# A change to a kernel

A Trainium2 kernel in raw Bass. Each change is traced through the code before it is run; then its result is given, and at the end why.

## The inputs

The reference program's inputs, by name, type and shape:

~~~text
x: float32 [6250, 256]
src: int32 [100000]
dst: int32 [100000]
edge_weight: float32 [100000]
L0_gnn_W0: float32 [256, 256]
L0_gnn_b0: float32 [256]
L0_gnn_g0: float32 [256]
L0_gnn_beta0: float32 [256]
L0_gnn_W1: float32 [256, 256]
L0_gnn_b1: float32 [256]
L0_gnn_g1: float32 [256]
L0_gnn_beta1: float32 [256]
L0_ffn_Wr: float32 [256, 8]
L0_ffn_br: float32 [8]
L0_ffn_ln_g: float32 [8, 256]
L0_ffn_ln_b: float32 [8, 256]
L0_ffn_W1: float32 [8, 256, 1024]
L0_ffn_b1: float32 [8, 1024]
L0_ffn_W2: float32 [8, 1024, 256]
L0_ffn_b2: float32 [8, 256]
L1_gnn_W_self: float32 [256, 256]
L1_gnn_b_self: float32 [256]
L1_gnn_W_msg: float32 [256, 256]
L1_gnn_b_msg: float32 [256]
L1_gnn_ln_gamma: float32 [256]
L1_gnn_ln_beta: float32 [256]
L1_ffn_attention_mask: float32 [8, 1, 1, 512]
L1_ffn_wr: float32 [256, 1]
L1_ffn_br: float32 [1]
L1_ffn_w1: float32 [256, 1024]
L1_ffn_b1: float32 [1024]
L1_ffn_w2: float32 [1024, 256]
L1_ffn_b2: float32 [256]
~~~

## The kernel

This version passes the check below. Parts that the changes do not touch are left out, as marked.

~~~python
from contextlib import ExitStack
import numpy as np
import concourse.bass as bass
from concourse import mybir
ALU = mybir.AluOpType
ACT = mybir.ActivationFunctionType
AX = mybir.AxisListType.X
F32 = mybir.dt.float32
BF16 = mybir.dt.bfloat16
F16 = mybir.dt.float16
U16 = mybir.dt.uint16
I32 = mybir.dt.int32
P = 128
N = 6250
D = 256
# ... lines 16 to 18 left out
NT = -(-N // P)
LAST = N - (NT - 1) * P
E = 100000
EC = 784
EROWS = E // EC
ETAIL = E - EROWS * EC
EU = 7
GROUPS = 4
SU = GROUPS * EU
HALF, QUARTERS = 4, 4
CH = EC
PLAN = HALF * QUARTERS
PIECES = -(-(E // P + NT) // (2 * PLAN)) * 2 * PLAN
QW = CH
# ... lines 33 to 40 stand in the diff
EVEN = EROWS // 16 * 16
KEYBITS = 13
# ... lines 43 to 45 left out
EX = 8
TOP = 2
FT = 256
MOE_TILES = (TOP * N + EX * (FT - 1)) // FT
KEEP = N // 2 - 1
MOD_TILES = -(-KEEP // FT)
MOD_COLS = MOD_TILES * FT // P
EPS = 1e-5
ROUNDS, WAYS = 4, 15
U = 7
# ... lines 56 to 63 stand in the diff
    def done(self, ins):
        ins.then_inc(self.sem, 1)
        self.n += 1
    def settle(self, but=0):
        self.eng.wait_ge(self.sem, self.base + self.n - but)
    def link(self, ins):
        self.done(ins)
        self.settle()
    def enter(self, i, per):
        self.start, self.per, self.base = self.n, per, i * per
    def leave(self, iterations):
        assert self.n - self.start == self.per, (self.n - self.start, self.per)
        self.n, self.base = self.start + iterations * self.per, 0
# ... lines 77 to 92 stand in the diff
    return dram[a * P:b * P, :].rearrange("(t p) d -> p t d", p=P)
class Program:
    def __init__(self, nc, ctx):
        self.nc, self.ctx, self.names, self.stage = nc, ctx, 0, ""
    def sb(self, name, shape, dt=F32, ctx=None):
        return (ctx or self.ctx).enter_context(self.nc.sbuf_tensor(self.stage + name, shape, dt))
    def ps(self, name, shape, ctx):
        return ctx.enter_context(self.nc.psum_tensor(self.stage + name, shape, F32))
    def sem(self, name, ctx):
        return self.nc.alloc_semaphore(self.stage + name)
def sort_edges_and_normalize(p, io, dram):
# ... lines 104 to 110 stand in the diff
        ones_row = p.plan[:, 0:MID // 2].bitcast(F16)
        pos = p.sb("pos", [P, EC], F32, ctx)
        pos_i = p.sb("pos_i", [P, EC], I32, ctx)
# ... lines 114 to 120 stand in the diff
        strip = p.sb("strip", [P, NT - 1 + TWICE], F16, ctx)
        chosen = p.sb("chosen", [TWICE, NT], F16, ctx)
# ... lines 123 to 125 left out
        fill = room[:, 0:2 * QW].bitcast(I32)
        zero = room[:, 2 * QW:2 * QW + 4 * D]
        wload = room[:, 2 * QW + 4 * D:2 * QW + 4 * D + 4 * KB * D].rearrange("p (k b d) -> p k b d", k=4, b=KB)
        xb = p.xb
        norm = RowNorm(p, ctx)
# ... lines 131 to 142 left out
        psw = [p.ps("psw", [P, 512], ctx), counted[:, 1, :]]
        s = lambda name: p.sem(name, ctx)
# ... lines 145 to 151 stand in the diff
            s("s_lane"), s("s_scaled"), s("s_hot"), s("s_placed"), s("s_whole"))
        s_seen, s_tools, s_mask, s_counted, s_full, s_excl, s_base, s_again, s_rank, s_pos = (
            s(n) for n in ("s_seen", "s_tools", "s_mask", "s_counted", "s_full", "s_excl", "s_base", "s_again", "s_rank",
                           "s_pos"))
        block = ctx.enter_context(nc.Block())
# ... lines 157 to 163 left out
        def _(pool):
# ... lines 165 to 179 left out
            nc.gpsimd.iota(p.part_no[:], [[0, 1]], base=0, channel_multiplier=1,
                           allow_small_or_imprecise_dtypes=True).then_inc(s_const, 1)
# ... lines 182 to 188 stand in the diff
                act.dma_start(wload[:, k, :, :], weights[k].rearrange("(b p) d -> p b d", p=P)).then_inc(s_wload, 16)
            for k in range(4):
# ... lines 191 to 196 left out
            with act.Fori(0, PLACED // U) as i:
                for j in range(U):
                    n = U * i + j
                    act.wait_ge(s_lane, n + 1)
                    for part, value in enumerate((edge_high, edge_low)):
                        nc.scalar.activation(hot[:, j, CH + part * P:CH + (part + 1) * P],
                                             hot[:, j, CH + 2 * P:CH + 3 * P], ACT.Copy,
                                             scale=value[:, bass.ds(n, 1)]).then_inc(s_scaled, 1)
            act.wait_ge(s_placed, U + PLACED + 2)
            nc.scalar.activation(p.edge_local[:, 0:CH].rearrange("p (b c) -> p b c", b=2),
                                 placed[0][:, :, 0:CH // 2], ACT.Copy, scale=float(LOW)).then_inc(s_whole, 1)
        @block.sync
        def _(sp):
            def load(out, source, sem):
                for a, b in ((0, EVEN), (EVEN, EROWS)):
                    sp.dma_start(out[a:b, :], source[a * EC:b * EC].rearrange("(p c) -> p c", c=EC)).then_inc(sem, 16)
                sp.dma_start(out[EROWS:EROWS + 1, 0:ETAIL],
                             source[EROWS * EC:E].rearrange("(a c) -> a c", a=1)).then_inc(sem, 16)
            sp.wait_ge(s_keyfill, 1)
            load(key[0], io["src"], s_keys0)
            sp.wait_ge(s_keyfill, 2)
            load(key[1], io["dst"], s_keys1)
            sp.wait_ge(s_keyfill, 3)
            load(weight, io["edge_weight"], s_keys1)
            sp.wait_ge(s_fill, 1)
            sp.dma_start(dram["table0"].rearrange("(p q) a -> p (q a)", p=P), fill[:, 0:QW]).then_inc(s_prefill, 16)
            sp.dma_start(dram["table1"].rearrange("(p q) a -> p (q a)", p=P), fill[:, :]).then_inc(s_prefill, 16)
            sp.wait_ge(s_xpad, 1)
            sp.dma_start(xb[:, 0:NT - 1, :], tiles(io["x"], 0, NT - 1)).then_inc(s_x, 16)
            sp.dma_start(xb[0:LAST, NT - 1, :], rows(io["x"], NT - 1, LAST)).then_inc(s_x, 16)
            sp.wait_ge(s_zero, 1)
            zeros = 0
            for name in ("moe_in", "moe_out"):
                flat = dram[name].rearrange("(g r) d -> g (r d)", r=4)
                total = flat.shape[0]
                first = 0 if name.endswith("in") else total - P // 4
                for g in range(first, total, P):
                    n = min(P, total - g)
                    sp.dma_start(flat[g:g + n, :], zero[0:n, :]).then_inc(s_zero, 16)
                    zeros += 1
            send_steps(sp, norm.made(), dram["xn"], xb, s_xnout)
            sp.wait_ge(s_xnout, 16 * STEPS)
# ... lines 239 to 246 left out
        def _(pe):
# ... lines 248 to 266 left out
            def rank(r):
                k, first, end, slots, order = runs[r]
                pe.wait_ge(s_base, k + 1)
                for t in range(NT):
# ... lines 271 to 274 left out
                    slot = slots[order[t % U]]
# ... lines 276 to 310 left out
        def _(dve):
            c = Chain(dve, s_dve)
            M = TWICE
            def count(k):
# ... lines 315 to 325 left out
                nc.vector.tensor_copy(full[0:M, :], running[0:M, EC - 1:EC]).then_inc(s_full, 1)
                dve.wait_ge(s_full, k + 1)
# ... lines 328 to 341 left out
            def rank(r):
                k, first, end, slots, order = runs[r]
# ... lines 344 to 351 left out
                with dve.Fori(0, STEPS) as i:
                    for u in range(U):
# ... lines 354 to 360 left out
                        nc.vector.copy_predicated(out, hit, slots[order[u]]).then_inc(s_pos, 1)
                dve.wait_ge(s_pos, 1 + NT * (r + 1))
            def places(part):
# ... lines 364 to 366 left out
            def address(k, part):
                nc.vector.scalar_tensor_tensor(out=addr[k][:, part], in0=lane[:, part], scalar=float(QW),
                                               in1=win_i[:, part], op0=ALU.mult, op1=ALU.add).then_inc(s_addr, 1)
            def tile_numbers(k):
# ... lines 371 to 374 left out
                c.link(nc.vector.tensor_copy(win[:], win_i[:]))
# ... lines 376 to 382 stand in the diff
            c.done(nc.vector.memset(p.ones[:], 1.0))
            c.done(nc.vector.memset(p.eps[:], EPS))
# ... lines 385 to 403 left out
            dve.wait_ge(s_keys0, 48)
# ... lines 405 to 411 stand in the diff
            address(0, part)
            rank(1)
            part = slice(SENT, EC)
# ... lines 415 to 417 left out
            c.link(nc.vector.tensor_single_scalar(pos_i[:, part], rec[0][:, part], LOWBITS, ALU.arith_shift_right))
            c.done(nc.vector.tensor_single_scalar(lane[:, part], rec[0][:, part], LOW - 1, ALU.bitwise_and))
            c.done(nc.vector.tensor_scalar(edge_high, pos_i[:, part], -float(NONE << (KEYBITS - LOWBITS)), None, ALU.add))
# ... lines 421 to 427 stand in the diff
            address(1, slice(0, EC))
            dve.wait_ge(s_const, 6)
            dve.wait_ge(s_x, 32)
            with dve.Fori(0, STEPS) as i:
                for u in range(U):
                    norm.take(flat(xb[:, bass.ds(U * i + u, 1), :]), U * i + u).then_inc(s_dve, 1)
# ... lines 434 to 452 left out
            dve.wait_ge(s_placed, U + PLACED + 1)
# ... lines 454 to 456 left out
            nc.vector.tensor_tensor(whole, whole, placed[1][:, :, 0:CH // 2], ALU.add).then_inc(s_whole, 1)
class RowNorm:
    def __init__(self, p, ctx):
        self.p = p
        tag = f"n{p.names}"
        p.names += 1
        self.stats = p.sb(tag + "stats", [P, NT, 6], F32, ctx)
        self.mean = p.sb(tag + "mean", [P, NT], F32, ctx)
        self.half = p.sb(tag + "half", [P, NT], F32, ctx)
        self.var = p.sb(tag + "var", [P, NT], F32, ctx)
        self.rstd = p.sb(tag + "rstd", [P, NT], F32, ctx)
        self.s_var = p.sem(tag + "s_var", ctx)
        self.s_std = p.sem(tag + "s_std", ctx)
        self.shift = p.sb(tag + "shift", [P, NT], F32, ctx)
        self.s_shift, self.s_by_dve, self.s_by_act = (p.sem(tag + x, ctx) for x in ("s_shift", "s_by_dve", "s_by_act"))
# ... lines 472 to 487 left out
    BY_DVE = 4
    def apply(self, dve, buf, out):
        v = self.p.nc.vector
        v.scalar_tensor_tensor(out=self.shift[:], in0=self.mean[:], scalar=-1.0, in1=self.rstd[:],
                               op0=ALU.mult, op1=ALU.mult).then_inc(self.s_shift, 1)
        with dve.Fori(0, STEPS) as i:
            for u in range(self.BY_DVE):
                t = bass.ds(U * i + u, 1)
                v.tensor_scalar(flat(out[:, t, :]), flat(buf[:, t, 0:D]), self.mean[:, t], self.rstd[:, t],
                                ALU.subtract, ALU.mult).then_inc(self.s_by_dve, 1)
    def apply_rest(self, act, buf, out):
        act.wait_ge(self.s_shift, 1)
        with act.Fori(0, STEPS) as i:
            for u in range(self.BY_DVE, U):
                t = bass.ds(U * i + u, 1)
                self.p.nc.scalar.activation(flat(out[:, t, :]), flat(buf[:, t, 0:D]), ACT.Identity,
                                            bias=self.shift[:, t], scale=self.rstd[:, t]).then_inc(self.s_by_act, 1)
# ... lines 505 to 509 left out
def flat(ap):
    return ap.rearrange("p a d -> p (a d)")
# ... lines 512 to 517 left out
class Binning:
    def __init__(self, p, ctx, bins, chunks):
# ... lines 520 to 572 left out
    def table(self, dve, c, k, row):
# ... lines 574 to 584 left out
def sum_over_edges(p, source, order, weighted, table, own=None):
    nc, v = p.nc, p.nc.vector
# ... lines 587 to 593 stand in the diff
        if weighted:
# ... lines 595 to 597 left out
        else:
# ... lines 599 to 614 stand in the diff
            s_put, s_flip, s_copied, s_own, s_taken, s_kept = (
# ... lines 616 to 618 left out
        if table is not None:
# ... lines 620 to 640 left out
            s_raw, s_dve, s_table, s_dense, s_ended, s_started, s_tiles, s_turned, s_kept_flip, s_low, s_high = (
# ... lines 642 to 646 left out
            parts = [(0, 512), (512, PIECES)]
            count_row = banks[1][0:1, PIECES - 512:PIECES - 512 + CH // EU]
        block = ctx.enter_context(nc.Block())
# ... lines 650 to 663 left out
        def _(sp):
            if table is not None:
                sp.dma_start(raw, table.rearrange("(p q) a -> p q a", p=P)).then_inc(s_raw, 16)
                sp.wait_ge(s_plan, 3)
            def step(i):
                _, used = nc.values_load_multi_w_load_instructions(
                    freed[:, bass.ds(GROUPS * i, GROUPS)], (mybir.EngineType.SP,), min_val=0, max_val=PIECES // HALF,
                    skip_runtime_bounds_check_because="the table counts groups of four pieces, from one up")
                for h in range(GROUPS):
                    if not (isinstance(i, int) and h < 2):
                        sp.wait_ge(s_sum, at_least_one(sp, used[h], PIECES // HALF))
                        sp.sem_inc(s_free, 1)
                    gate(sp, s_got[h], 16 * EU * i + 16 * EU, s_landed)
# ... lines 677 to 680 left out
        def _(act):
# ... lines 682 to 694 left out
            def step(i, owns):
                for h in range(GROUPS):
                    q = h // 2
                    if h % 2 == 0 and q < owns:
                        nc.scalar.activation(own_row[:, q, :], flat(p.xb[:, bass.ds(2 * i + q, 1), :]),
                                             ACT.Copy).then_inc(s_put, 1)
                    if q < owns:
                        if h % 2 == 0:
                            act.wait_ge(s_flip, 2 * i + q + 1)
                            nc.scalar.activation(own_flip[:, q, :], ps_flip[q][:, 0:D], ACT.Copy).then_inc(s_copied, 1)
                        else:
                            gate(act, s_own, 2 * i + q + 1, s_taken)
                            nc.scalar.activation(flat(p.xb[:, bass.ds(2 * i + q, 1), :]), ps_own[q][:, 0:D],
                                                 ACT.Copy).then_inc(s_kept, 1)
# ... lines 709 to 712 left out
        def _(pool):
            if not weighted:
# ... lines 715 to 734 stand in the diff
                pe.wait_ge(s_ended, 2)
                for half, (a, b) in enumerate(parts):
# ... lines 737 to 743 left out
                pe.wait_ge(s_dense, fields)
# ... lines 745 to 758 left out
                for b in range(BLOCKS):
                    first, end = BLOCK * b, BLOCK * b + reach[b]
# ... lines 761 to 772 left out
            pe.wait_ge(s_ready, 1)
            def step(i, owns):
                for k in range(PER):
# ... lines 776 to 783 left out
                    pe.wait_ge(s_landed, at_least_one(pe, need[k % QUARTERS], CH // EU))
                    pe.wait_ge(s_onehot, PER * i + k + 1)
# ... lines 786 to 809 left out
        def _(dve):
# ... lines 811 to 887 left out
            def build(k, c, built):
                out = onehot[:, k * HALF:(k + 1) * HALF, :]
                number = p.iota[:].unsqueeze(1).to_broadcast([P, HALF, P])
                local = p.edge_local[:, bass.ds(c, HALF)].unsqueeze(2).to_broadcast([P, HALF, P])
                ins = v.tensor_tensor(out, number, local, ALU.is_equal)
                if weighted:
                    ins.then_inc(s_built, 1)
                    dve.wait_ge(s_built, built)
                    weight = p.edge_weight[:, bass.ds(c, HALF)].unsqueeze(2).to_broadcast([P, HALF, P])
# ... lines 897 to 933 left out
class Project:
    def __init__(self, p, ctx, rhs, cols, put, take, then):
        self.p, self.rhs, self.cols, self.put, self.take, self.then = p, rhs, cols, put, take, then
        n = len(rhs)
        self.slots = p.sb("pr_rows", [P, U, n, D], F32, ctx)
        self.flip = p.sb("pr_flip", [P, U, n * D], F32, ctx)
        self.spare = p.sb("pr_spare", [P, 6], F32, ctx)
        self.ps_flip = [p.ps(f"pr_psflip{i}", [P, 512], ctx) for i in range(4)]
        self.ps_out = [p.ps(f"pr_psout{i}", [P, 512], ctx) for i in range(4)]
        self.s_put, self.s_flip, self.s_copied, self.s_out, self.s_taken = (
            p.sem(f"pr_{x}", ctx) for x in ("s_put", "s_flip", "s_copied", "s_out", "s_taken"))
# ... lines 945 to 1003 left out
    def act(self, act):
        nc, n = self.p.nc, len(self.rhs)
        for k in range(3):
            nc.scalar.activation(self.spare[:, 3 + k:4 + k], self.p.eps[:], ACT.Copy).then_inc(self.s_copied, 1)
        def tile(t, u, more):
            act.wait_ge(self.s_flip, t + 1)
# ... lines 1010 to 1059 stand in the diff
        deg = p.sb("g_deg", [P, NT], F32, ctx)
        norm, norm2 = RowNorm(p, ctx), RowNorm(p, ctx)
        def put(t, slots):
# ... lines 1063 to 1076 left out
        s_dve, s_scaled, s_active = s("s_dve"), s("s_scaled"), s("s_active")
        s_summed, s_centered, s_copy = s("s_summed"), s("s_centered"), s("s_copy")
        s_old = [s(f"s_old{u}") for u in range(U)]
        if scatters is not None:
            scatter = second_scatter(p, ctx)
        block = ctx.enter_context(nc.Block())
# ... lines 1083 to 1125 left out
        def _(pe):
            pr.pe(pe)
        @block.scalar
        def _(act):
            pr.act(act)
            norm.root(act)
            with act.Fori(0, STEPS) as i:
                for u in range(U):
                    act.wait_ge(s_scaled, U * i + u + 1)
                    out = flat(p.xb[:, bass.ds(U * i + u, 1), :]) if residual is None else active[:, u, :]
                    nc.scalar.activation(out, scaled[:, u, :], func).then_inc(s_active, 1)
            if residual is not None:
                norm2.root(act)
                norm2.apply_rest(act, p.acc, p.xb)
# ... lines 1140 to 1146 stand in the diff
                send_steps(sp, [(s_active, U)], copy, p.xb, s_copy)
                sp.wait_ge(s_copy, 16 * STEPS)
        else:
            @block.sync
            def _(sp):
                sp.wait_ge(pr.s_taken, NT + 3)
                for u in range(U):
                    sp.dma_start(old[:, u, :], rows(residual, u)).then_inc(s_old[u], 16)
                with sp.Fori(0, STEPS - 2) as i:
                    for u in range(U):
                        sp.wait_ge(s_summed, U * i + u + 1)
                        sp.dma_start(old[:, u, :], residual[bass.ds(P * (U * i + U + u), P), :]).then_inc(s_old[u], 16)
                for u in range(U):
                    t = U * (STEPS - 1) + u
                    n = LAST if t == NT - 1 else P
                    sp.wait_ge(s_summed, t - U + 1)
                    sp.dma_start(old[0:n, u, :], rows(residual, t, n)).then_inc(s_old[u], 16)
def route_to_experts(p):
    nc, v = p.nc, p.nc.vector
    with ExitStack() as outer:
        logits = p.sb("r_logits", [P, NT, EX], F32, outer)
        with ExitStack() as ctx:
# ... lines 1169 to 1175 left out
            s_dve = p.sem("r_s_dve", ctx)
            block = ctx.enter_context(nc.Block())
            @block.vector
            def _(dve):
                c = Chain(dve, s_dve)
                pr.dve(dve, c)
                p.norm_in.finish(dve, c)
            @block.tensor
            def _(pe):
                pr.pe(pe)
            @block.scalar
            def _(act):
                pr.act(act)
                p.norm_in.root(act)
        with ExitStack() as ctx:
# ... lines 1191 to 1193 left out
            first = p.sb("r_first", [P, NT], F32, ctx)
# ... lines 1195 to 1198 left out
            s_dve, s_gap, s_exp = (p.sem("r2_" + n, ctx) for n in ("s_dve", "s_gap", "s_exp"))
# ... lines 1200 to 1203 left out
            def _(pe):
                b.products(pe, 0, None, b.s_count)
            @block.scalar
            def _(act):
                act.wait_ge(s_gap, 1)
                nc.scalar.activation(gap[:], gap[:], ACT.Exp).then_inc(s_exp, 1)
            @block.vector
            def _(dve):
# ... lines 1212 to 1233 left out
                v.tensor_tensor(gap[:], top[1][:], top[0][:], ALU.subtract).then_inc(s_gap, 1)
# ... lines 1235 to 1251 left out
                c.link(v.tensor_tensor(p.tile_plan[0:1, 2:MOE_TILES, 1], p.tile_plan[0:1, 2:MOE_TILES, 0],
                                       p.tile_plan[0:1, 0:MOE_TILES - 2, 0], ALU.not_equal))
                dve.wait_ge(s_exp, 1)
                c.link(v.tensor_scalar(p.share[:, 0, :], gap[:], 1.0, None, ALU.add))
# ... lines 1256 to 1315 stand in the diff
                    t = U * i + u
                    x = flat(p.acc[:, bass.ds(t, 1), 0:D])
                    dve.wait_ge(s_got[u], 16 * choices * i + 16 * choices)
                    for k in range(choices - 1):
                        c.link(v.scalar_tensor_tensor(out=x, in0=got[:, u, k, :], scalar=share[:, k, bass.ds(t, 1)],
                                                      in1=x, op0=ALU.mult, op1=ALU.add))
                    k = choices - 1
# ... lines 1323 to 1329 stand in the diff
            norm.finish(dve, c)
            norm.apply(dve, p.acc, p.xb)
        @block.sync
        def _(sp):
            done_per = U * per_tile
            with sp.Fori(0, STEPS - 1) as i:
                sp.wait_ge(s_dve, done_per * i + done_per)
                sp.dma_start(sent[bass.ds(P * U * i, P * U), :].rearrange("(t p) d -> p t d", p=P),
                             p.acc[:, bass.ds(U * i, U), 0:D]).then_inc(s_sent, 16)
            sp.wait_ge(s_dve, done_per * STEPS)
            first = U * (STEPS - 1)
            sp.dma_start(tiles(sent, first, NT), p.acc[:, first:NT, 0:D]).then_inc(s_sent, 16)
            send_steps(sp, norm.made(), normed, p.xb, s_sent)
# ... lines 1343 to 1355 stand in the diff
            norm.apply_rest(act, p.acc, p.xb)
def ffn(p, source, result, count, weights, experts, func, scatters):
    nc, v = p.nc, p.nc.vector
    W1, W2, b1, b2 = weights
    with ExitStack() as ctx:
# ... lines 1361 to 1381 left out
        if scatters is not None:
            scatter = second_scatter(p, ctx)
        block = ctx.enter_context(nc.Block())
        pairs = (count - 4) // 2
# ... lines 1386 to 1507 left out
        def _(act):
            def tile(t, k, uses, left):
                if experts:
                    e = expert(act, t)
                for j in range(HB):
                    bias = flat(b1[:, bass.ds(e, 1), j:j + 1]) if experts else b1[:, j:j + 1]
                    if j % 2 == 0:
                        act.wait_ge(s_up, UPS * t + j // 2 + 1)
                    nc.scalar.activation(hT[:, k, j, :], ps_h[j // 2][:, j % 2, :], func, bias=bias).then_inc(s_act, 1)
            over_tiles(act, tile)
        @block.vector
        def _(dve):
# ... lines 1520 to 1533 left out
            def tile(t, k, uses, left):
# ... lines 1535 to 1541 left out
                for blk in range(2):
                    bias = flat(b2[:, bass.ds(e, 1), :]) if experts else b2[:]
                    v.tensor_tensor(y[:, k, blk, :], ps_y[k][:, blk, :], bias, ALU.add).then_inc(s_y, 1)
            over_tiles(dve, tile)
# ... lines 1546 to 1552 stand in the diff
        weight = p.share[:, 0, :]
        W1, W2, b1, b2 = weights
        w1, w2 = p.sb("f_w1", [P, KB, H], F32, outer), p.sb("f_w2", [P, HB, D], F32, outer)
        token, home, share = p.place_i[:, 0, 0:MOD_COLS], p.place_i[:, 1, 0:MOD_COLS], p.share[:, 1, 0:MOD_COLS]
        s_weights, s_base, s_kept = (p.sem("h_" + n, outer) for n in ("s_weights", "s_base", "s_kept"))
        with ExitStack() as ctx:
# ... lines 1559 to 1563 left out
            s_dve = p.sem("h_s_dve", ctx)
            block = ctx.enter_context(nc.Block())
            @block.vector
            def _(dve):
                pr.dve(dve, Chain(dve, s_dve))
            @block.tensor
            def _(pe):
                pr.pe(pe)
            @block.scalar
            def _(act):
                pr.act(act)
            @block.gpsimd
            def _(pool):
                for i in range(STEPS):
                    own = p.acc[:, U * i:U * i + U, 0:D]
                    nc.gpsimd.tensor_tensor(own, own, p.xb[:, U * i:U * i + U, :], ALU.add).then_inc(s_base, 1)
            @block.sync
            def _(sp):
                x_dram, base_dram = (pair.rearrange("(t p) (c d) -> c p t d", p=P, c=2)[c] for c in range(2))
                for i in range(STEPS):
                    t = slice(U * i, U * i + U)
                    sp.dma_start(x_dram[:, t, :], p.xb[:, t, :]).then_inc(s_kept, 16)
# ... lines 1586 to 1593 left out
                sp.dma_start(tiles(out, U * (STEPS - 1), NT - 1), p.acc[:, U * (STEPS - 1):NT - 1, 0:D]).then_inc(s_kept, 16)
                sp.dma_start(rows(out, NT - 1, LAST), p.acc[0:LAST, NT - 1, 0:D]).then_inc(s_kept, 16)
        with ExitStack() as ctx:
# ... lines 1597 to 1605 left out
            s_dve, s_n, s_sum, s_hot, s_found = (p.sem("h2_" + n, ctx) for n in ("s_dve", "s_n", "s_sum", "s_hot", "s_found"))
# ... lines 1607 to 1637 left out
            def _(sp):
                sp.wait_ge(s_weights, 32)
                sp.wait_ge(s_kept, 16 * (3 * STEPS + 1))
            @block.vector
            def _(dve):
# ... lines 1643 to 1668 left out
                def search(r, values, first):
                    c.link(v.memset(at, first))
                    for n in range(ROUNDS):
                        step = float((WAYS + 1) ** (ROUNDS - 1 - n))
# ... lines 1673 to 1740 left out
        with ExitStack() as ctx:
# ... lines 1742 to 1753 left out
            s_flip, s_xT, s_up, s_act, s_down, s_y, s_done, s_zero, s_sent = (
# ... lines 1755 to 1758 left out
            def _(pool):
                for t in range(MOD_TILES):
                    for blk in range(2):
                        pool.indirect_dma_start(held(t)[:, blk, :, :].rearrange("p k d -> p (k d)"), None, pair,
                                                bass.IndirectOffsetOnAxis(ap=token[:, 2 * t + blk:2 * t + blk + 1], axis=0)
                                                ).then_inc(s_x[t], 16)
                for t in range(MOD_TILES):
                    pool.wait_ge(s_done, 2 * t + 2)
                    for blk in range(2):
                        pool.indirect_dma_start(out, bass.IndirectOffsetOnAxis(ap=home[:, 2 * t + blk:2 * t + blk + 1], axis=0),
                                                held(t)[:, blk, 1, :], None, bounds_check=N - 1,
                                                oob_is_err=False).then_inc(s_sent, 16)
                pool.wait_ge(s_sent, 32 * MOD_TILES)
# ... lines 1772 to 1817 left out
            def _(act):
                for t in range(MOD_TILES):
                    for j in range(HB):
                        if j % 2 == 0:
                            act.wait_ge(s_up, UPS * t + j // 2 + 1)
                        nc.scalar.activation(hT[:, t % 2, j, :], ps_h[j // 2][:, j % 2, :], ACT.Gelu_apprx_tanh,
                                             bias=b1[:, j:j + 1]).then_inc(s_act, 1)
# ... lines 1825 to 1849 left out
def columns(ap):
    return ap.rearrange("(b p) -> p b", p=P)
def build(nc, io, out):
    dram = {name: nc.dram_tensor(name, shape, dt).ap() for name, shape, dt in (
        ("table0", (P * QW, 1), I32), ("table1", (P * QW, 2), I32), ("xn", (NT * P, D), F32),
        ("h1", (NT * P, D), F32), ("x2", (NT * P, D), F32),
        ("moe_in", (MOE_TILES * FT, D), F32), ("moe_out", (MOE_TILES * FT + P, D), F32),
        ("pair", (NT * P, 2 * D), F32))}
    with ExitStack() as ctx:
# ... lines 1859 to 1870 stand in the diff
        p.moe_b1, p.moe_b2, p.mod_b1 = p.sb("moe_b1", [P, EX, HB]), p.sb("moe_b2", [P, EX, D]), p.sb("mod_b1", [P, HB])
        row_params = {name: p.sb("row_" + name, [P, D]) for name in
# ... lines 1873 to 1877 left out
        p.norm_in, p.norm_out = RowNorm(p, ctx), RowNorm(p, ctx)
        p.table1 = dram["table1"]
# ... lines 1880 to 1889 left out
        for name, row in row_params.items():
# ... lines 1891 to 1894 left out
                make(p, *args)
# ... lines 1896 to 1909 stand in the diff
        stage("gnn2", gnn_dense, 3, False, None,
              row_params["L1_gnn_ln_gamma"], row_params["L1_gnn_ln_beta"], ACT.Gelu, dram["x2"], None, None)
        stage("half", modulate_half, dram["pair"], out,
              (io["L1_ffn_w1"], io["L1_ffn_w2"], p.mod_b1, row_params["L1_ffn_b2"][:]))
def kernel(**inputs):
# ... lines 1915 to 1917 left out
    arrays, io = {}, {}
    for name in INS:
        a = np.ascontiguousarray(inputs[name])
        arrays[f"in_{name}"] = a
        io[name] = nc.dram_tensor(f"in_{name}", a.shape, mybir.dt.from_np(a.dtype), kind="ExternalInput").ap()
# ... lines 1923 to 1926 left out
~~~

## The check

Each version is built for the chip and then run in the instruction-level simulator with its race detector on. The run must end, and the outputs must be finite and agree with the reference within bounds. A version can fail by a data race, a semaphore race, a deadlock, NaN or inf, wrong values, a read of memory that it has not written, or a refusal by the build. The simulator fills memory that was never written with NaN and refuses most reads of bytes that still belong to an earlier tile.

## Change 1, to the kernel above

~~~diff
--- before.py
+++ after.py
@@ -33,8 +33,7 @@
 BLOCK = 112
 BLOCKS = CH // BLOCK
 SE = 7
-SGROUPS = 7
-SSTEP = SGROUPS * SE
+FLYING = 7 * SE
 SENT = 392
 PLACED = EC - SENT
 MID = EC // 2
@@ -56,8 +55,8 @@
 STEPS = NT // U
 TWICE = 64 + NT
 assert CH % SU == 0 and CH * P >= E and BLOCKS * BLOCK == CH and BLOCK < P and CH < 1 << 10
-assert PLACED == MID and PLACED % U == 0 and SENT % SSTEP == 0
-assert STEPS * U == NT and EC % SSTEP == 0 and MOE_TILES % 2 == 0
+assert PLACED == MID and PLACED % U == 0
+assert STEPS * U == NT and MOE_TILES % 2 == 0
 class Chain:
     def __init__(self, eng, sem):
         self.eng, self.sem, self.n, self.base = eng, sem, 0, 0
@@ -77,16 +76,6 @@
 def gate(eng, sem, value, passed):
     eng.wait_ge(sem, value)
     eng.sem_inc(passed, 1)
-class PoolWait:
-    def __init__(self, p, pool, sem):
-        self.p, self.pool, self.sem = p, pool, sem
-        p.nc.gpsimd.memset(p.idle[:], 0.0).then_inc(sem, 1)
-        pool.wait_ge(sem, 1)
-    def __call__(self, sem, value, before):
-        self.pool.wait_ge(self.sem, before + 1)
-        self.pool.wait_ge(sem, value)
-        self.p.nc.gpsimd.tensor_tensor(self.p.idle[:, 0:1], self.p.idle[:, 1:2], self.p.idle[:, 1:2],
-                                       ALU.add).then_inc(self.sem, 1)
 def rows(dram, t, n=P):
     return dram[t * P:t * P + n, :]
 def tiles(dram, a, b):
@@ -104,7 +93,7 @@
     nc = p.nc
     with ExitStack() as ctx:
         key = [p.sb(f"key{k}", [P, EC], I32, ctx) for k in range(2)]
-        weight = p.weight1
+        weight = p.edge_weight[:, 0:EC]
         win_i = p.sb("win_i", [P, EC], I32, ctx)
         win = p.sb("win", [P, EC], F16, ctx)
         mask = p.sb("mask", [P, U, EC], F16, ctx)
@@ -114,7 +103,7 @@
         lane = p.sb("lane", [P, EC], I32, ctx)
         local = p.sb("local_sh", [P, EC], I32, ctx)
         addr = [p.sb("addr0", [P, EC], I32, ctx), p.addr1]
-        rec = [p.sb("rec0", [P, EC], I32, ctx), p.rec1]
+        rec = [p.sb("rec0", [P, EC], I32, ctx)[:], p.rec1[:, :, 0]]
         running, base_i = pos_i[:].bitcast(F32), lane
         before = p.sb("before16", [P, P], F16, ctx)
         before_twice = p.plan[0:NT, MID // 2:MID // 2 + TWICE].bitcast(F32)
@@ -145,7 +134,7 @@
         s_const, s_keys0, s_keys1, s_keyfill = s("s_const"), s("s_keys0"), s("s_keys1"), s("s_keyfill")
         s_dve, s_addr, s_fill, s_prefill = s("s_dve"), s("s_addr"), s("s_fill"), s("s_prefill")
         s_zero, s_xpad, s_x, s_xnout = s("s_zero"), s("s_xpad"), s("s_x"), s("s_xnout")
-        scatter = Scatter(p, ctx, dram["table0"], addr[0], [rec[0]])
+        scatter = Scatter(p, ctx, dram["table0"], addr[0], rec[0].unsqueeze(2))
         s_wload, s_wT, s_wcopied = s("s_wload"), s("s_wT"), s("s_wcopied")
         s_pool, s_small = s("s_pool"), s("s_small")
         s_lane, s_scaled, s_hot, s_placed, s_whole = (
@@ -182,7 +171,8 @@
             nc.gpsimd.iota(p.node_no[:], [[P, NT]], base=0, channel_multiplier=1,
                            allow_small_or_imprecise_dtypes=True).then_inc(s_const, 1)
             pool.wait_ge(s_prefill, 32)
-            scatter.run(pool, [(0, SENT // SSTEP, (s_addr, 1))])
+            pool.wait_ge(s_addr, 1)
+            scatter.run(pool, 0, SENT)
         @block.scalar
         def _(act):
             for k in range(4):
@@ -376,7 +366,7 @@
                 c.link(nc.vector.tensor_scalar(pos[:], win[:], float(NT), float(1 << 24), ALU.is_ge, ALU.mult))
             for k in range(2):
                 nc.vector.memset(key[k][:], (NT + 14) * P).then_inc(s_keyfill, 1)
-            nc.vector.memset(weight[:], 0.0).then_inc(s_keyfill, 1)
+            nc.vector.memset(weight, 0.0).then_inc(s_keyfill, 1)
             nc.vector.memset(fill, NONE << KEYBITS).then_inc(s_fill, 1)
             nc.vector.memset(xb[:, NT - 1, :], 0.0).then_inc(s_xpad, 1)
             nc.vector.memset(zero, 0.0).then_inc(s_zero, 1)
@@ -405,7 +395,8 @@
             tile_numbers(0)
             count(0)
             dve.wait_ge(s_keys1, 96)
-            c.link(nc.vector.tensor_tensor(rec[0][:], local[:], key[1][:], ALU.bitwise_or))
+            c.done(nc.vector.tensor_copy(p.rec1[:].bitcast(F32)[:, :, 1], weight))
+            c.link(nc.vector.tensor_tensor(rec[0], local[:], key[1][:], ALU.bitwise_or))
             rank(0)
             part = slice(0, SENT)
             places(part)
@@ -421,7 +412,7 @@
             c.settle()
             c.link(nc.vector.tensor_copy(edge_low, lane[:, part]))
             tile_numbers(1)
-            c.link(nc.vector.tensor_tensor(rec[1][:], local[:], key[0][:], ALU.bitwise_or))
+            c.link(nc.vector.tensor_tensor(rec[1], local[:], key[0][:], ALU.bitwise_or))
             count(1)
             rank(2)
             places(slice(0, EC))
@@ -587,7 +578,6 @@
     with ExitStack() as ctx:
         cols = D if weighted else D + 1
         fields = 2 if weighted else 1
-        row_slot = p.sb("row_slot", [P, SU], I32, ctx)
         got = p.sb("got", [P, SU, cols], F32, ctx)
         onehot = p.sb("onehot", [P, QUARTERS * HALF, P], F32, ctx)
         spare = p.sb("spare", [P, 4], F32, ctx)
@@ -599,16 +589,14 @@
             banks = [p.ps(f"sums{i}", [P, 512], ctx) for i in range(8)]
             sums = [[banks[half * HALF + j][:, 0:cols] for j in range(HALF)] for half in range(2)]
         s = lambda name: p.sem(name, ctx)
-        s_rows = [s(f"s_rows{h}") for h in range(GROUPS)]
         s_got = [s(f"s_got{h}") for h in range(GROUPS)]
         s_added = [s(f"s_added{j}") for j in range(HALF)]
-        s_filled, s_ready, s_built, s_onehot, s_sum = (
-            s("s_filled"), s("s_ready"), s("s_built"), s("s_onehot"), s("s_sum"))
+        s_ready, s_built, s_onehot, s_sum = s("s_ready"), s("s_built"), s("s_onehot"), s("s_sum")
         s_landed, s_free = s("s_landed"), s("s_free")
         if own is not None:
             own_rhs, own_biases = own
             own_row, own_flip = p.sb("own_row", [P, 2, D], F32, ctx), p.sb("own_flip", [P, 2, D], F32, ctx)
-            own_bias = p.weight1[0:1, 0:D]
+            own_bias = p.rec1[0:1, 0:D // 2, :].rearrange("a c f -> a (c f)").bitcast(F32)
             ps_flip = [p.ps(f"own_ps_flip{q}", [P, 512], ctx) for q in range(2)]
             ps_own = [p.ps(f"own_ps{q}", [P, 512], ctx) for q in range(2)]
             banks = banks + ps_flip + ps_own
@@ -715,20 +703,13 @@
                 pool.wait_ge(s_ready, 1)
             if table is not None:
                 pool.wait_ge(s_table, 1)
-            def step(i):
-                for h in range(GROUPS):
-                    if not isinstance(i, int):
-                        gate(pool, s_free, GROUPS * i - GROUPS + h + 1, s_filled)
-                    nc.gpsimd.tensor_copy(row_slot[:, h * EU:(h + 1) * EU],
-                                          p.edge_row[:, bass.ds(SU * i + h * EU, EU)]).then_inc(s_rows[h], 1)
-                    gate(pool, s_rows[h], i + 1, s_filled)
-                    for u in range(h * EU, (h + 1) * EU):
-                        pool.indirect_dma_start(
-                            got[:, u, 0:D], None, source,
-                            bass.IndirectOffsetOnAxis(ap=row_slot[:, u:u + 1], axis=0)).then_inc(s_got[h], 16)
-            step(0)
-            with pool.Fori(1, CH // SU) as i:
-                step(i)
+            for g in range(CH // EU):
+                if g >= GROUPS:
+                    pool.wait_ge(s_free, g - GROUPS + 1)
+                for c in range(EU * g, EU * (g + 1)):
+                    pool.indirect_dma_start(got[:, c % SU, 0:D], None, source,
+                                            bass.IndirectOffsetOnAxis(ap=p.edge_row[:, c:c + 1], axis=0)
+                                            ).then_inc(s_got[g % GROUPS], 16)
         @block.tensor
         def _(pe):
             if table is not None:
@@ -1010,50 +991,19 @@
             nc.scalar.activation(self.flip[:, u, :], self.ps_flip[BANK[u]][:, 0:n * D], ACT.Copy).then_inc(self.s_copied, 1)
         self.steps(act, tile)
 class Scatter:
-    def __init__(self, p, ctx, table, addr, fields):
-        self.p, self.table, self.source, self.fields = p, table, addr, fields
-        self.addr = p.sb("sc_addr", [P, SSTEP], I32, ctx)
-        self.rec = p.sb("sc_rec", [P, SSTEP, len(fields)], I32, ctx)
-        self.s_idle = p.sem("sc_s_idle", ctx)
-        self.s_slot = [p.sem(f"sc_s_slot{h}", ctx) for h in range(SGROUPS)]
-        self.s_sent = [p.sem(f"sc_s_sent{h}", ctx) for h in range(SGROUPS)]
-    def run(self, pool, parts):
-        p, copies = self.p, 1 + len(self.fields)
-        start = parts[0][0]
-        ready = PoolWait(p, pool, self.s_idle)
-        def fill(h, step):
-            slots, columns = slice(h * SE, (h + 1) * SE), bass.ds(SSTEP * step + h * SE, SE)
-            pairs = [(self.addr[:, slots], self.source[:, columns])]
-            pairs += [(self.rec[:, slots, k], field[:, columns]) for k, field in enumerate(self.fields)]
-            for out, value in pairs:
-                if value.dtype == F32:
-                    out = out.bitcast(F32)
-                p.nc.gpsimd.tensor_copy(out, value).then_inc(self.s_slot[h], 1)
-        def send(h):
-            for u in range(h * SE, (h + 1) * SE):
-                pool.indirect_dma_start(self.table, bass.IndirectOffsetOnAxis(ap=self.addr[:, u:u + 1], axis=0),
-                                        self.rec[:, u, :], None, bounds_check=P * QW - 1,
-                                        oob_is_err=False).then_inc(self.s_sent[h], 16)
-        for n, (first, end, gate) in enumerate(parts):
-            if gate is not None:
-                pool.wait_ge(*gate)
-            if n == 0:
-                for h in range(SGROUPS):
-                    fill(h, start)
-                    pool.wait_ge(self.s_slot[h], copies)
-                    send(h)
-                first += 1
-            with pool.Fori(first - start - 1, end - start - 1) as k:
-                for h in range(SGROUPS):
-                    ready(self.s_sent[h], 16 * SE * k + 16 * SE, 2 * (SGROUPS * k + h))
-                    pool.wait_ge(self.s_idle, 2 * (SGROUPS * k + h) + 2)
-                    fill(h, start + 1 + k)
-                    ready(self.s_slot[h], copies * k + 2 * copies, 2 * (SGROUPS * k + h) + 1)
-                    send(h)
-        for h in range(SGROUPS):
-            pool.wait_ge(self.s_sent[h], 16 * SE * (parts[-1][1] - start))
+    def __init__(self, p, ctx, table, addr, rec):
+        self.p, self.table, self.addr, self.rec = p, table, addr, rec
+        self.s_sent = p.sem("sc_s_sent", ctx)
+    def run(self, pool, first, end):
+        for c in range(first, end):
+            if (c - first) % SE == 0 and c - first > FLYING:
+                pool.wait_ge(self.s_sent, 16 * (c - first - FLYING))
+            pool.indirect_dma_start(self.table, bass.IndirectOffsetOnAxis(ap=self.addr[:, c:c + 1], axis=0),
+                                    self.rec[:, c, :], None, bounds_check=P * QW - 1,
+                                    oob_is_err=False).then_inc(self.s_sent, 16)
+        pool.wait_ge(self.s_sent, 16 * (end - first))
 def second_scatter(p, ctx):
-    return Scatter(p, ctx, p.table1, p.addr1, [p.rec1, p.weight1])
+    return Scatter(p, ctx, p.table1, p.addr1, p.rec1)
 def gnn_dense(p, wk, mean_of_edges, row_bias, gamma, beta, func, residual, copy, scatters):
     nc, v = p.nc, p.nc.vector
     with ExitStack() as ctx:
@@ -1140,7 +1090,7 @@
         if scatters is not None:
             @block.gpsimd
             def _(pool):
-                scatter.run(pool, [(*scatters, None)])
+                scatter.run(pool, *scatters)
         if residual is None:
             @block.sync
             def _(sp):
@@ -1256,60 +1206,42 @@
                 c.link(v.reciprocal(p.share[:, 0, :], p.share[:, 0, :]))
                 c.link(v.tensor_tensor(p.share[:, 1, :], gap[:], p.share[:, 0, :], ALU.mult))
 def dispatch(p, into, places, choices):
-    nc, v = p.nc, p.nc.vector
+    nc = p.nc
     with ExitStack() as ctx:
-        row = p.sb("d_row", [P, U, D], F32, ctx)
-        slot = p.sb("d_slot", [P, U, TOP], I32, ctx)
-        s = lambda name: p.sem("d_" + name, ctx)
-        s_idle, s_start = s("s_idle"), s("s_start")
-        s_full = [s(f"s_full{u}") for u in range(U)]
-        s_sent = [s(f"s_sent{u}") for u in range(U)]
+        s_sent = p.sem("d_s_sent", ctx)
         block = ctx.enter_context(nc.Block())
+        norm = p.norm_in
         @block.vector
         def _(dve):
-            def fill(t, u):
-                x = flat(p.xb[:, bass.ds(t, 1), :])
-                v.tensor_scalar(row[:, u, :], x, p.norm_in.mean[:, bass.ds(t, 1)],
-                                p.norm_in.rstd[:, bass.ds(t, 1)], ALU.subtract, ALU.mult).then_inc(s_full[u], 1)
-                for k in range(choices):
-                    v.tensor_copy(slot[:, u, k:k + 1], p.place_i[:, k, bass.ds(t, 1)]).then_inc(s_full[u], 1)
-            for u in range(U):
-                fill(u, u)
-            with dve.Fori(0, STEPS - 1) as i:
-                for u in range(U):
-                    dve.wait_ge(s_sent[u], 16 * choices * i + 16 * choices)
-                    fill(U * i + U + u, u)
+            norm.apply(dve, p.xb, p.xb)
+        @block.scalar
+        def _(act):
+            norm.apply_rest(act, p.xb, p.xb)
         @block.gpsimd
         def _(pool):
-            ready = PoolWait(p, pool, s_idle)
-            with pool.Fori(0, STEPS) as i:
-                for u in range(U):
-                    ready(s_full[u], (choices + 1) * i + choices + 1, U * i + u)
-                    for k in range(choices):
-                        pool.indirect_dma_start(into[0:places, :], bass.IndirectOffsetOnAxis(ap=slot[:, u, k:k + 1], axis=0),
-                                                row[:, u, :], None, bounds_check=places - 1,
-                                                oob_is_err=False).then_inc(s_sent[u], 16)
-            for u in range(U):
-                pool.wait_ge(s_sent[u], 16 * choices * STEPS)
+            for t in range(NT):
+                i, u = divmod(t, U)
+                if u < norm.BY_DVE:
+                    pool.wait_ge(norm.s_by_dve, norm.BY_DVE * i + u + 1)
+                else:
+                    pool.wait_ge(norm.s_by_act, (U - norm.BY_DVE) * i + u - norm.BY_DVE + 1)
+                for k in range(choices):
+                    pool.indirect_dma_start(into[0:places, :], bass.IndirectOffsetOnAxis(ap=p.place_i[:, k, t:t + 1], axis=0),
+                                            p.xb[:, t, :], None, bounds_check=places - 1,
+                                            oob_is_err=False).then_inc(s_sent, 16)
+            pool.wait_ge(s_sent, 16 * choices * NT)
 def combine(p, source, choices, share, norm, sent, normed):
     nc, v = p.nc, p.nc.vector
     with ExitStack() as ctx:
         got = p.sb("c_got", [P, U, TOP, D], F32, ctx)
-        slot = p.sb("c_slot", [P, U, TOP], I32, ctx)
         s = lambda name: p.sem("c_" + name, ctx)
-        s_idle, s_dve, s_sent = s("s_idle"), s("s_dve"), s("s_sent")
+        s_dve, s_sent = s("s_dve"), s("s_sent")
         per_tile = choices + 1
-        s_slot = [s(f"s_slot{u}") for u in range(U)]
         s_got = [s(f"s_got{u}") for u in range(U)]
         block = ctx.enter_context(nc.Block())
         @block.vector
         def _(dve):
             c = Chain(dve, s_dve)
-            def fill(t, u):
-                for k in range(choices):
-                    v.tensor_copy(slot[:, u, k:k + 1], p.place_i[:, k, bass.ds(t, 1)]).then_inc(s_slot[u], 1)
-            for u in range(U):
-                fill(u, u)
             with dve.Fori(0, STEPS) as i:
                 c.enter(i, U * per_tile)
                 for u in range(U):
@@ -1323,7 +1255,6 @@
                     c.done(v.scalar_tensor_tensor(out=x, in0=got[:, u, k, :], scalar=share[:, k, bass.ds(t, 1)],
                                                   in1=x, op0=ALU.mult, op1=ALU.add))
                     c.settle()
-                    fill(t + U, u)
                     c.done(norm.take(x, t))
             c.leave(STEPS)
             c.settle()
@@ -1343,13 +1274,13 @@
             sp.wait_ge(s_sent, 16 * 2 * STEPS)
         @block.gpsimd
         def _(pool):
-            ready = PoolWait(p, pool, s_idle)
-            with pool.Fori(0, STEPS) as i:
-                for u in range(U):
-                    ready(s_slot[u], choices * i + choices, U * i + u)
-                    for k in range(choices):
-                        pool.indirect_dma_start(got[:, u, k, :], None, source,
-                                                bass.IndirectOffsetOnAxis(ap=slot[:, u, k:k + 1], axis=0)).then_inc(s_got[u], 16)
+            for t in range(NT):
+                if t >= U:
+                    pool.wait_ge(s_dve, per_tile * (t - U) + choices)
+                for k in range(choices):
+                    pool.indirect_dma_start(got[:, t % U, k, :], None, source,
+                                            bass.IndirectOffsetOnAxis(ap=p.place_i[:, k, t:t + 1], axis=0)
+                                            ).then_inc(s_got[t % U], 16)
         @block.scalar
         def _(act):
             norm.root(act)
@@ -1546,7 +1477,7 @@
         if scatters is not None:
             @block.gpsimd
             def _(pool):
-                scatter.run(pool, [(*scatters, None)])
+                scatter.run(pool, *scatters)
 def modulate_half(p, pair, out, weights):
     nc, v = p.nc, p.nc.vector
     with ExitStack() as outer:
@@ -1859,12 +1790,12 @@
         p = Program(nc, ctx)
         p.ident, p.before, p.upto, p.ones, p.iota = (p.sb(n, [P, P]) for n in ("ident", "before", "upto", "ones", "iota"))
         p.chunk_no, p.part_no, p.node_no = p.sb("chunk_no", [P, PIECES]), p.sb("part_no", [P, 1]), p.sb("node_no", [P, NT])
-        p.eps, p.idle = p.sb("eps", [P, 1]), p.sb("idle", [1, 2])
+        p.eps = p.sb("eps", [P, 1])
         p.acc, p.xb = p.sb("acc", [P, NT, D + 1]), p.sb("xb", [P, NT, D])
         p.edge_row = p.sb("edge_row", [P, CH], I32)
         p.edge_local, p.edge_weight = (p.sb(n, [P, PIECES + PLAN]) for n in ("edge_local", "edge_weight"))
-        p.addr1, p.rec1, p.weight1 = p.sb("addr1", [P, EC], I32), p.sb("rec1", [P, EC], I32), p.sb("weight1", [P, EC])
-        p.place_i, p.share = p.sb("place_i", [P, TOP, NT + U], I32), p.sb("share", [P, TOP, NT])
+        p.addr1, p.rec1 = p.sb("addr1", [P, EC], I32), p.sb("rec1", [P, EC, 2], I32)
+        p.place_i, p.share = p.sb("place_i", [P, TOP, NT], I32), p.sb("share", [P, TOP, NT])
         p.wT, p.Wr, p.mod_wr = p.sb("wT", [P, 4, KB, D]), p.sb("Wr", [P, KB, EX]), p.sb("mod_wr", [P, KB, 1])
         p.br, p.mod_br = p.sb("br", [P, EX]), p.sb("mod_br", [P, 1])
         p.ln_g, p.ln_b = p.sb("ln_g", [P, KB, EX]), p.sb("ln_b", [P, KB, EX])
@@ -1896,14 +1827,14 @@
         stage("sort", sort_edges_and_normalize, io, dram)
         stage("sum0", sum_over_edges, dram["xn"], 0, False, dram["table0"])
         stage("gnn0", gnn_dense, 0, True, row_params["L0_gnn_b0"], row_params["L0_gnn_g0"],
-              row_params["L0_gnn_beta0"], ACT.Silu, None, dram["h1"], (0, 2))
+              row_params["L0_gnn_beta0"], ACT.Silu, None, dram["h1"], (0, EC // 8))
         stage("sum1", sum_over_edges, dram["h1"], 0, False, None)
         stage("gnn1", gnn_dense, 1, True, row_params["L0_gnn_b1"], row_params["L0_gnn_g1"],
-              row_params["L0_gnn_beta1"], ACT.Silu, io["x"], None, (2, 4))
+              row_params["L0_gnn_beta1"], ACT.Silu, io["x"], None, (EC // 8, EC // 4))
         stage("route", route_to_experts)
         stage("moe_in", dispatch, dram["moe_in"], MOE_TILES * FT, TOP)
         stage("moe", ffn, dram["moe_in"], dram["moe_out"], MOE_TILES,
-              (io["L0_ffn_W1"], io["L0_ffn_W2"], p.moe_b1, p.moe_b2), True, ACT.Gelu, (4, EC // SSTEP))
+              (io["L0_ffn_W1"], io["L0_ffn_W2"], p.moe_b1, p.moe_b2), True, ACT.Gelu, (EC // 4, EC))
         stage("moe_out", combine, dram["moe_out"], TOP, p.share, p.norm_out, dram["x2"], dram["xn"])
         stage("sum2", sum_over_edges, dram["xn"], 1, True, dram["table1"],
               ([p.wT[:, 2, kb, :] for kb in range(KB)], [row_params["L1_gnn_b_self"], row_params["L1_gnn_b_msg"]]))
~~~

### Trace

1. The diff, hunk by hunk.
 - Constants: `SGROUPS`, `SSTEP` go; `FLYING = 7 * SE` = 49; asserts shrink.
 - `PoolWait` and `p.idle` go.
 - Sort: `weight` becomes `p.edge_weight[:, 0:EC]`; `rec` becomes APs, `rec[1]` being `p.rec1[:, :, 0]`; a copy fills `rec1[:, :, 1]`.
 - `sum_over_edges`: `row_slot`, `s_rows`, `s_filled` go; gathers take offsets from `p.edge_row`; `own_bias` moves into `rec1`.
 - `Scatter`: seven slots and seven `s_sent[h]` become one `s_sent`, with offsets and data read in place.
 - `dispatch`: normalizes `p.xb` in place, then scatters.
 - `combine`: `slot` goes; the pool waits on `s_dve`.
 - `place_i` loses U columns; `weight1` goes; `rec1` doubles; scatter bounds become columns.

2. Weight storage. `PIECES` = ceil(830/32)*32 = 832, so `edge_weight` has 848 F32 columns and 0:784 fits. The memset increments `s_keyfill` to 3, SP waits for 3, and three loads follow. DVE waits `s_keys1` 96, which is all 48 + 48 increments of both loads, and then copies to `rec1`'s second field. The next `c.link` settles both that copy and the OR. If `edge_high` or `edge_low` aliases this storage (definitions left out), they are written after that settle. The copy adds one to the chain's own count. Row 127 beyond `ETAIL` = 100000 - 127*784 = 432 holds the memset zeros. Closed.

3. Shapes of the new records. `rec[0].unsqueeze(2)` is [128, 784, 1], and `self.rec[:, c, :]` is [128, 1] for a one-column table. `p.rec1[:, c, :]` is [128, 2] for the two-column `table1`, field 0 being the key and field 1 the weight bits, as the old `[p.rec1, p.weight1]` gave. The strided writes are to SBUF at 4-byte elements, which is legal. `weight1`'s 3136 bytes per partition move into `rec1`, so space does not grow there; the removed slots free more.

4. `own_bias` takes `rec1[0:1, 0:128, :]`, flattened to 256 contiguous words. Its stage is sum2; the last scatter reading `rec1` is in `moe`, and `run` ends with a full wait. No live record is overwritten.

5. Gathers in `sum_over_edges`. There are 784/7 = 112 groups. Groups 0 to 3 start at once; group 4 waits `s_free` 1. SP skips `sem_inc` for groups 0 and 1, so increment 1 comes at group 2, after gates on `s_got[0]` and `s_got[1]` at 112. Can group 4 fill `s_got[0]` before SP's wait for 112? No: that gate comes earlier in SP's order. A middle one, group 56, needs 53 and gets it at SP group 54, past the gate of group 52. The last, 111, needs 108; SP gives it at group 109, whose own gathers needed only 106. No cycle, and SP gives 110 in all. Slot reuse matches `c % SU`. `edge_row` is no longer copied, but the same `s_ready`/`s_table` waits precede its read. Closed.

6. `dispatch`. `norm.apply` computes `shift` and DVE handles u 0..3, ACT u 4..6, on disjoint tiles. Pool t=0 waits `s_by_dve` 1; t=4 waits `s_by_act` 1; t=24 (i=3, u=3) waits 16; t=48 (i=6, u=6) waits `s_by_act` 21 = 3*7. DVE and ACT are strict FIFO by the Trainium skill's page on the TensorE (queue depths), so an intermediate count names one instruction. `shift` is guarded for ACT by `s_shift`. Does `xb` need its old values later? The printed `combine` adds into `p.acc` and writes `xb` anew; nothing printed rereads the old `xb` (the lines left out of `ffn` cannot be traced). The only wait on the DMA semaphore is the full 16*2*49 = 1568.

7. `combine`. `per_tile` = 3: link, done, settle, then `take`. Tile 7 waits `s_dve` 2, which is the second multiply-add of tile 0, and both `got` reads are then done. Tile 48 waits 3*41+2 = 125. The following link settles the previous `take` too, so 3n+2 is unambiguous. `s_got[u]` is refilled only after DVE passed its wait for that slot. The reads of `place_i` reach column 48 at most. Closed.

8. `Scatter.run`. The wait is `pool.wait_ge(self.s_sent, 16 * (c - first - FLYING))` when `(c - first) % SE == 0 and c - first > FLYING`. At offset 49 there is no wait. At 56 it is `s_sent >= 112`, with 56 DMAs issued, offsets 0 to 55, all incrementing the one semaphore. What are the increments that meet 112? The intended ones are those of offsets 0 to 6, each adding 16. Nothing orders DMAs 0 to 6 before 7 to 55: all are issued with no wait in between.

9. Test against engine order. The Trainium skill's DMA page says that a DMA's 16 increments come from 16 engines that finish independently, and that two DMAs in flight sharing one semaphore let a wait pass on the later one's early increments; it asks for one semaphore per in-flight slot. So 112 can be met by 7 whole DMAs, or by parts of all 56. A single Pool queue does not make it a full count. At offset 63 the wait is 224 with 63 issued; in the sort stage the last is at offset 385, 5376 with 385 issued. In gnn0 (0 to 98) the waits run at 56, 63, ..., 98 excluded, so six of them. In `moe` (196 to 784) they run to offset 581.

10. Does the loose wait harm data? Each DMA reads its own column of `addr` and `rec`, nothing rewrites them during the run, and the final `16 * (end - first)` is the full count. So values stay right; the wait only limits what is in flight. The check, however, counts a wait that different increments can meet as a failure in itself. The removed code waited `16 * SE * k + 16 * SE` on `s_sent[h]`, always all that had been issued on that semaphore. Other DMA waits in the printed code are full counts as well: `s_x[t]`, `s_got[u]`, `s_old[u]`, `s_keys1` 96, `s_prefill` 32. The new throttle is the one partial count.

11. Neighbouring concerns. The sort run begins after `s_prefill` 32 and `s_addr` 1, and `rec[0]` was settled before `address(0, part)`. Bounds 98, 196 and 784 equal 2, 4 and 16 steps of 49. No DVE line printed later writes `addr[0][:, 0:392]` or `rec[0]`.

12. Weighing. Memory order, slot reuse, shapes and counts close. What remains is the throttle in `Scatter.run`, first met in the sort stage at offset 56, present on every schedule as an ambiguity among 56 unordered DMAs. Whether the detector follows a wait that guards no data is the uncertainty. The forecast is a semaphore race reported at that wait.

Verdict before the run: it fails with a semaphore race (chance of passing: 37 in 100).

### Result

The version failed with a semaphore race.

~~~text
SemaphoreRace: Pool (I-237) waits for semaphore $127 sort_sc_s_sent >= 112, which can be met by Pool (I-69) (incremented it to 16), Pool (I-72) (incremented it to 32), Pool (I-75) (incremented it to 48), Pool (I-78) (incremented it to 64), Pool (I-81) (incremented it to 80), Pool (I-84) (incremented it to 96), Pool (I-87) (incremented it to 112) and also by Pool (I-216) (incremented it to 800), Pool (I-219) (incremented it to 816), Pool (I-222) (incremented it to 832), Pool (I-225) (incremented it to 848), Pool (I-228) (incremented it to 864), Pool (I-231) (incremented it to 880), Pool (I-234) (incremented it to 896): on hardware the wait may pass after either.
~~~

## Trying a fix

Steps 8 and 9 found it: `sort_sc_s_sent >= 112` is met by I-69 to I-87, offsets 0 to 6, and also by I-216 to I-234, offsets 49 to 55. Each group in flight needs its own semaphore, with waits counting everything issued on it.

~~~diff
--- before.py
+++ after.py
@@ -994,13 +994,17 @@
     def __init__(self, p, ctx, table, addr, rec):
         self.p, self.table, self.addr, self.rec = p, table, addr, rec
-        self.s_sent = p.sem("sc_s_sent", ctx)
+        self.s_sent = [p.sem(f"sc_s_sent{h}", ctx) for h in range(FLYING // SE)]
     def run(self, pool, first, end):
+        issued = [0] * len(self.s_sent)
         for c in range(first, end):
-            if (c - first) % SE == 0 and c - first > FLYING:
-                pool.wait_ge(self.s_sent, 16 * (c - first - FLYING))
+            h = (c - first) // SE % len(issued)
+            if (c - first) % SE == 0 and issued[h]:
+                pool.wait_ge(self.s_sent[h], issued[h])
             pool.indirect_dma_start(self.table, bass.IndirectOffsetOnAxis(ap=self.addr[:, c:c + 1], axis=0),
                                     self.rec[:, c, :], None, bounds_check=P * QW - 1,
-                                    oob_is_err=False).then_inc(self.s_sent, 16)
-        pool.wait_ge(self.s_sent, 16 * (end - first))
+                                    oob_is_err=False).then_inc(self.s_sent[h], 16)
+            issued[h] += 16
+        for h, count in enumerate(issued):
+            pool.wait_ge(self.s_sent[h], count)
 def second_scatter(p, ctx):
     return Scatter(p, ctx, p.table1, p.addr1, p.rec1)
~~~

Seven semaphores each carry one group of seven DMAs. At offset 49 Pool waits for 112 on the first, all issued there; the next group on it comes after that wait. The final waits cover every DMA. The six extra semaphores per scatter are fewer than the removed code had. All four runs in `sort`, `gnn0`, `gnn1` and `moe` use this method. The remaining risk is a later fault in `dispatch`, `combine`, the gathers or left-out lines that this race hid. Chance of passing: 77 in 100.

The patched version passed the check.

The pass confirms that a full count per semaphore removes the race. The patched version was not run on a chip. It cures the fault and keeps the change's in-place operands. It gives up the change's later first wait, now at offset 49 instead of 56. "each carry one group of seven DMAs" is false: groups follow on each semaphore, 84 DMAs in `moe`, one group in flight at a time. The printed lines show no other place to mend.

## Why change 1 failed

The deciding rule is on the Trainium skill's DMA page: DMAs in flight that share a semaphore fill each other's counts, so a count that leaves out some of those in flight does not prove that the earlier ones landed. Before the change, `self.s_sent[h]` gave each group its own count, awaited in full before the next group was sent on it.

On a chip the early pass spoils no data by the printed code: every DMA reads its own column, nothing printed rewrites it during the run, and the last wait is full. Only the limit on scatters in flight becomes loose; whether that could strain the Pool descriptor carveout is not run.

The trace in hindsight. Step 8 decided it, with step 9's rule.

Step 1 is false in "seven slots": the old `Scatter` had `SSTEP` = 49 slots, in seven groups of seven. Step 10 is false in counting `s_x[t]` and `s_old[u]` among the waits in the printed code: only their increments are printed, so those counts cannot be checked. The verdict rests on neither. Among the numbers that recount as written are 5376 at offset 385, six waits in gnn0, and 110 `s_free` increments.

The result settles step 12's doubt: the detector does report a wait that guards no reused memory. The patched version leaves `dispatch`, `combine` and the gathers as they were, so the closings of steps 5 to 7 agree with its pass. Step 2 left the aliasing of `edge_high` and `edge_low` to left-out lines.

To carry over. When per-group DMA semaphores are merged into one, compare each wait's value with the total issued on that semaphore by then. A throttle that waits for less is a semaphore race, even if it guards no data, where an increment that it leaves out is ordered neither after the wait nor after the increments that it counts. The DMAs of offsets 0 to 55 here, issued with no wait between them, are in that case.
